# A change to a kernel

A Trainium2 kernel in raw Bass. Each change is traced through the code before it is run; then its result is given, and at the end why.

## The inputs

From the reference program:

~~~python
kernel_name = 'mk_decoder_preln_d1_seqx_r4_06ee3f'
~~~

The reference program's inputs, by name, type and shape:

~~~text
x: float32 [2, 1024, 256]
ctx_1024: float32 [2, 77, 256]
mask_BxS2_ik0: int32 [2, 77]
L0_attn_W_in: float32 [256, 4096]
L0_attn_b_in: float32 [4096]
L0_attn_W_out: float32 [1024, 256]
L0_attn_b_out: float32 [256]
L0_xattn_Wq: float32 [256, 256]
L0_xattn_bq: float32 [256]
L0_xattn_Wk: float32 [256, 256]
L0_xattn_bk: float32 [256]
L0_xattn_Wv: float32 [256, 256]
L0_xattn_bv: float32 [256]
L0_xattn_Wo: float32 [256, 256]
L0_xattn_bo: float32 [256]
L0_ffn_gate_w: float32 [8, 256]
L0_ffn_rms_w: float32 [256]
L0_ffn_W1: float32 [8, 704, 256]
L0_ffn_W2: float32 [8, 704, 256]
L0_ffn_W3: float32 [8, 256, 704]
~~~

## The kernel

This version passes the check below. Parts that the changes do not touch are left out, as marked.

~~~python
from contextlib import ExitStack
import concourse.bass as bass
from concourse import mybir
ALU = mybir.AluOpType
ACT = mybir.ActivationFunctionType
AX = mybir.AxisListType
F32 = mybir.dt.float32
F32R = mybir.dt.float32r
BF16 = mybir.dt.bfloat16
U32 = mybir.dt.uint32
P = 128
B, T, D = 2, 1024, 256
H, DH = 16, 64
DC = D // P
NT = B * T // P
SB = T // P
HALF = T // 2
# ... lines 18 to 28 left out
KC = 77
# ... lines 30 to 33 left out
XROWS = tuple(min(P, XK - P * j) for j in range(XCH))
HEAD0 = tuple(P * j // KC for j in range(XCH))
HEADS = tuple((P * j + XROWS[j] - 1) // KC - HEAD0[j] + 1 for j in range(XCH))
XSLOT = tuple(sum(HEADS[:j]) for j in range(XCH + 1))
LOGITS = ((0, 0, 0, 6), (1, 0, 6, 2), (1, 2, 8, 4), (2, 0, 12, 4))
LBANKS = ((0, 0, 6), (1, 6, 6), (2, 12, 4))
E, DE = 8, 704
NC = -(-DE // P)
DEL = DE - (NC - 1) * P
ET = NT + E
ES = 2 * ET
TT = 2 * P
W_PIECES = 3
NEG = -1e9
C_ID, C_SQ, C_ONES, C_SK, C_HM, C_IOTA, C_UNIT, C_VM, C_W = 0, 128, 256, 320, 322, 330, 338, 339, 339 + XSLOT[-1]
R_TRI, R_ONES, R_POS, R_TILE, R_STEP = 0, P, 2 * P, 3 * P, 3 * P + ES
R_EXCL = R_STEP + SB
R_SIGN, R_TOK = R_EXCL + 9 * E, R_EXCL + 10 * E
R_LANE = R_TOK + NT
R_PAD = R_LANE + 1
R_W = R_PAD + 1
def constants(np):
    c = np.zeros((P, C_W), np.float32)
    c[:, C_ID:C_ID + P] = np.eye(P)
    for h in range(2):
        r = slice(h * DH, (h + 1) * DH)
        c[r, C_SK + h] = 1.0
    c[:, C_SQ:C_SQ + P] = 0.25
    c[:, C_ONES:C_ONES + DH] = 1.0
    c[np.arange(P), C_HM + np.arange(P) // XD] = 1.0
    c[:, C_IOTA:C_IOTA + E] = np.arange(E)
# ... lines 65 to 69 left out
def router_constants(np):
    c = np.zeros((P, R_W), np.float32)
    c[:, R_TRI:R_TRI + P] = np.triu(np.ones((P, P)), 1)
    c[:, R_ONES:R_ONES + P] = 1.0
    c[:, R_POS:R_POS + P] = np.arange(P)
    c[:, R_TILE:R_TILE + ES] = np.arange(ES)
    c[:, R_STEP:R_STEP + SB] = np.arange(SB) * TT
    c[:, R_STEP] = -1.0
    c[:, R_EXCL:R_EXCL + 9 * E] = np.tril(np.ones((9, E)), -1).reshape(-1)
    c[:, R_SIGN:R_SIGN + E - 1] = [(-1) ** k for k in range(E - 1)]
    c[:, R_TOK:R_TOK + NT] = np.arange(NT)
    c[:, R_LANE] = np.arange(P) + 1
    c[:, R_PAD] = np.arange(P) + NT * P + 1
    return c
def program(nc, x, ctx_t, mask, w_in, b_in, w_out, w_x, b_cols, rows_in, gate_w, w1, w2, w3, consts, r_consts, out):
    with ExitStack() as ctx:
        def sb(name, shape, dt=F32):
            return ctx.enter_context(nc.sbuf_tensor(name, shape, dt))
        def psum(name, shape, dt=F32):
            return ctx.enter_context(nc.psum_tensor(name, shape, dt))
        def sem(name):
            return ctx.enter_context(nc.semaphore(name))
        ps_s = psum("ps_s", [P, 2, T])
        ps_o = psum("ps_o", [P, T])
        ps_p = psum("ps_p", [P, T])
        h_t = nc.dram_tensor("h_t", [PAIRS, P, T], F32, kind="Internal").ap()
        y_rows = nc.dram_tensor("y_rows", [NT * P + P, D], F32, kind="Internal").ap()
        acc = nc.dram_tensor("acc", [NT * P + P, D], F32, kind="Internal").ap()
        cst = sb("cst", [P, C_W])
        xn_hi = sb("xn_hi", [P, DC, B * T], F32R)
        xn_lo = sb("xn_lo", [P, DC, B * T], F32R)
        stats = sb("stats", [P, NT, 6])
        mean_var = sb("mean_var", [P, NT, 2])
        std = sb("std", [P, NT])
# ... lines 104 to 123 left out
        wts = sb("wts", [P, 2, SB, T])
# ... lines 125 to 171 left out
        w_full = sb("w_full", [P, 2, NT, E])
# ... lines 173 to 176 left out
        def take(n):
            room_at[0] += n
            return room[:, room_at[0] - n:room_at[0]]
# ... lines 180 to 182 left out
        rc = take(R_W)
# ... lines 184 to 186 left out
        w3_sb = take(2 * W3).rearrange("p (s n d) -> p s n d", s=2, n=NC)
        y_in = qk[:, 0:2 * D].rearrange("p (s d) -> p s d", s=2)
# ... lines 189 to 195 left out
        w3_long = [x[:, W3_AT:W3_AT + (NC - 1) * D].rearrange("p (n d) -> p n d", d=D) for x in (x_hi_flat, x_lo_flat)]
        w3_short = [x[DEL:P, 0:D] for x in wqk_flat]
        h_four = [v[:].rearrange("p (n t) -> p n t", t=TT) for v in (k_hi, k_lo)]
        h_two = [v.rearrange("p (n t) -> p n t", t=TT) for v in wvg_flat]
        h_all = x_sb.rearrange("p n d -> p (n d)")[:, 0:NC * TT].rearrange("p (n t) -> p n t", t=TT)
        s_up = [rinv[:, 0:2 * TT], rinv[:, 2 * TT:4 * TT], qk_sq[:, 0:2 * TT]]
        def h_part(j, n):
            return h_four[j][:, n] if n < 4 else h_two[j][:, n - 4]
        o_sb = norms[:, 0:2 * D].rearrange("p (s d) -> p s d", s=2)
        x_first = [wts[:, 1, a:a + 2, :].rearrange("p a (b d) -> p (a b) d", d=D) for a in (0, 6)]
        zeros = wts[:, 1, 4, 0:D]
        room_at[0] = tile_at
        a17 = take((NT + 1) * E // 2).bitcast(BF16).rearrange("p (n e) -> p n e", e=E)
        sums = take(P).bitcast(BF16)
        over = take(E * SB).rearrange("p (e n) -> p e n", e=E)
        nt_e = take(E)
        ex_t = take(9 * E).rearrange("p (k e) -> p k e", e=E)
        starts = take(9)
        st128 = take(E)
# ... lines 215 to 221 stand in the diff
        flat = (v_aug[:].rearrange("p a b t -> p (a b t)"), vg[:].rearrange("p a t -> p (a t)"))
        oh_lo = [v[:, 0:NT * P // 2].bitcast(BF16).rearrange("p (n s) -> p n s", s=P) for v in flat]
        oh_hi = [v[:, 0:NT * ES].bitcast(BF16).rearrange("p (n j e) -> p n j e", j=2, e=ES) for v in (norms, qk)]
        flat_o, flat_h = (v[:].rearrange("p a t -> p (a t)") for v in (o_step, head_rows))
        OW = 3 * NT * ES // 2
        oh_w = [v.bitcast(BF16).rearrange("p (j n e) -> p j n e", j=3, e=ES) for v in (flat_o[:, 0:OW], flat_h[:, 2 * T - OW:])]
        w_parts = sb("w_parts", [P, 3, 2 * NT], BF16)
        w_rest = sb("w_rest", [P, 2, 2 * NT])
        w_slot = sb("w_slot", [P, ES])
        tok_put = sb("tok_put", [P, 2], U32)
        tab_i = sb("tab_i", [P, 2 * ET + 10], mybir.dt.int32)
        slot_i = sb("slot_i", [P, 2 * NT], U32)
        hl_i = sb("hl_i", [P, 4 * NT], U32)
        tok_i = sb("tok_i", [P, ES], U32)
        tok_now = sb("tok_now", [P, 2], U32)
        names = ("x_in", "xb_in", "cst_in", "c_in", "fill_s", "fill_ok", "xnb_ok", "max8_ok", "at_ok", "stats_ok", "aggr_ok", "std_ok", "rstd_ok", "xn_ok", "tr_ok", "xnt_ok",
# ... lines 238 to 242 left out
                 "ht_in", "ht_odd", "y_mm", "pt_mm", "xt_mm", "avx_mm", "q_mm", "ot_mm", "lg_mm", "out_mm", "yt_mm", "gl_mm",
                 "x1_ok", "st_ok", "mv_ok", "xn2_ok", "xnt2_ok", "ptd_ok", "den_ok", "o_ok", "qt_ok", "ot_ok", "l_ok",
                 "lmax_ok", "x2_ok", "st2_ok", "mv2_ok", "xin_ok", "y_ok", "yt_ok", "gl_ok", "yr_out",
# ... lines 246 to 253 stand in the diff
        C_IN, CTX_IN, CST_IN = 16 * (4 + 1 + 4 + 1 + 1), 16 * 3 * DC, 16 * (1 + 8)
        xn = [wts[:, 0, a:a + 2, :].rearrange("p a (b d) -> p (a b) d", d=D) for a in (0, 6)]
        TILES_AT = 2 * ET + E + 1
        block = ctx.enter_context(nc.Block())
        @block.sync
        def _(sp):
# ... lines 260 to 273 left out
            def store_pair(p):
                sp.wait_ge(S_.x_in, 16)
                sp.wait_ge(S_.h_ok, p + 1)
                sp.dma_start(h_t[bass.ds(p, 1)].rearrange("a p t -> p (a t)"), o_raw[:]).then_inc(S_.h_out, 16)
# ... lines 278 to 280 left out
                    src = b_in[k // 2, (k % 2) * DH:(k % 2 + 1) * DH]
                    sp.dma_start(b_all[h * DH:(h + 1) * DH, k], src).then_inc(S_.cst_in, 16)
            sp.dma_start(x_first[1], x[1].rearrange("(n p) d -> p n d", p=P)).then_inc(S_.xb_in, 16)
            load_vg(0, 0)
            sp.wait_ge(S_.zero_ok, 1)
            sp.dma_start(y_rows[NT * P:], zeros).then_inc(S_.zero_out, 16)
            sp.dma_start(acc[NT * P:], zeros).then_inc(S_.zero_out, 16)
            load_qk(1, 1)
            for k in range(4):
                sp.dma_start(w_x_sb[:, k], w_x[k].rearrange("(c p) n -> p c n", p=P)).then_inc(S_.c_in, 16)
            sp.dma_start(b_qk_x[:], b_cols).then_inc(S_.c_in, 16)
            for k in range(4):
# ... lines 293 to 330 left out
            sp.dma_start(rc, r_consts).then_inc(S_.rc_in, 16)
# ... lines 332 to 335 left out
            def load_tile(src, par):
                sp.dma_start(h_tile[:, par], src).then_inc((S_.ht_in, S_.ht_odd)[par], 16)
            def store_rows(i):
                sp.wait_ge(S_.x_in, 16)
                sp.wait_ge(S_.y_ok, i + 1)
                sp.dma_start(y_rows[bass.ds(i * P, P)], y_n).then_inc(S_.yr_out, 16)
# ... lines 342 to 344 left out
                sp.dma_start(acc[bass.ds(i * P, P)], base_rows).then_inc(S_.ab_out, 16)
            def load_expert(e, slot):
                for k, w in enumerate((w1, w2)):
                    sp.dma_start(w12[:, slot, k], w[bass.ds(e, 1)].rearrange("e (c p) n -> p (e c) n", p=P)).then_inc(S_.e_in, 16)
                sp.dma_start(w3_sb[:, slot, 0:NC - 1], w3[bass.ds(e, 1), 0:(NC - 1) * P].rearrange(
                    "e (n p) d -> p (e n) d", p=P)).then_inc(S_.e_in, 16)
                sp.dma_start(w3_sb[DEL:P, slot, NC - 1], w3[bass.ds(e, 1), (NC - 1) * P:DE].rearrange(
                    "e p d -> p (e d)")).then_inc(S_.e_in, 16)
# ... lines 353 to 379 left out
            tiles = sp.value_load(tab_i[0:1, TILES_AT:TILES_AT + 1], min_val=NT - 3, max_val=ET - 3) + 3
# ... lines 381 to 386 left out
        def _(pe):
# ... lines 388 to 606 left out
            def logits(i, n, m0, m1):
# ... lines 608 to 613 left out
                for m, (bank, at, h, heads) in enumerate(LOGITS[m0:m1], m0):
                    c, h0 = h // HPC, h % HPC
                    rhs = k_blk[:, bass.ds(((i >> 3) & 1) * DC + c, 1), h0:h0 + heads, :].rearrange("p a h k -> p (a h k)")
                    at = (bank % 2) * HALF + at * KC
# ... lines 618 to 620 left out
            def turn_p(i, g, n):
# ... lines 622 to 628 left out
                for j in range(4 * g, min(4 * g + 4, XCH)):
                    at = (g % 2) * HALF + (j % 4) * P
# ... lines 631 to 721 left out
            rank = ps_s[:, 0, 0:(NT + 1) * E]
            a_flat = a17.rearrange("p n e -> p (n e)")
            pe.matmul(rank, sums[:, 0:P], a_flat, start=True, stop=True)
            for j in range(1, NT + 1):
# ... lines 726 to 733 stand in the diff
            def turn_in(k, n):
                for q in (S_.yg_even, S_.yg_odd):
                    pe.wait_ge(q, 16 * (k + 1))
                if n >= 1:
                    pe.wait_ge(S_.ytt_ok, 2 * k)
                for half in range(2):
                    for c in range(DC):
                        mm = pe.transpose(ps_o[:, c * TT + half * P:c * TT + (half + 1) * P], y_in[:, half, c * P:(c + 1) * P], ident)
                mm.then_inc(S_.yt2_mm, 1)
# ... lines 743 to 749 left out
            def up_gate(k, g, n):
                if g == 0:
                    pe.wait_ge(S_.ytt_ok, 2 * k + 2)
                pe.wait_ge(S_.wlo_ok, W_PIECES * k + g + 1)
                if n >= 1:
                    pe.wait_ge(S_.hm_ok, W_PIECES * (k - 1) + g + 1)
                if g < 2:
                    for j in range(2):
                        for kind in range(2):
                            out = ps_s[:, g, kind * HALF + j * TT:kind * HALF + (j + 1) * TT]
                            mm = hidden(k, out, [lambda c, w=w: w[g][:, kind, c, j * P:(j + 1) * P] for w in w_wide])
                else:
                    for kind in range(2):
                        hidden(k, ps_p[:, kind * HALF:kind * HALF + TT], [lambda c, w=w: w[:, kind, c] for w in w_fifth])
                    mm = hidden(k, ps_p[:, TT:2 * TT], [lambda c, w=w: w[:, c].rearrange("p k n -> p (k n)") for w in w_both])
                mm.then_inc(S_.ug_mm, 1)
            def down(k, n):
# ... lines 767 to 773 stand in the diff
                    for at, j in enumerate(order):
                        r = slice(DEL, P) if j == NC - 1 else slice(0, P)
                        h_hi, h_lo = (h_part(v, j)[r, half * P:(half + 1) * P] for v in range(2))
                        w_hi, w_lo = (w3_short if j == NC - 1 else [w[:, j] for w in w3_long])
# ... lines 778 to 801 stand in the diff
            tiles = pe.value_load(tab_i[0:1, TILES_AT:TILES_AT + 1], min_val=NT - 3, max_val=ET - 3) + 3
            turn_in(0, 0)
            expert_tile(0, 0)
            expert_tile(1, 1)
# ... lines 806 to 812 stand in the diff
            dve.memset(eps_d[:], EPS_D)
            dve.memset(eps_ln[:], EPS_LN)
# ... lines 815 to 853 left out
            def copy_q(n):
# ... lines 855 to 857 left out
                dve.tensor_scalar(q32[:], ps_p[:], bias(0, n), -2.0, ALU.add, ALU.mult).then_inc(S_.q_ok, 1)
            def copy_k(n):
# ... lines 860 to 863 left out
                dve.tensor_scalar(k32[:], src, bias(1, n), None, ALU.add).then_inc(S_.k_cp, 1)
# ... lines 865 to 877 left out
            def copy_k2(n):
                dve.wait_ge(S_.k2_mm, n + 1)
                dve.tensor_copy(k2[:], ps_o[:, 0:NB] if isinstance(n, int) and n == 0 else ps_s[:, 0, 0:NB]).then_inc(S_.k2_ok, 1)
            def copy_vt(n):
                dve.wait_ge(S_.v_proj, n + 1)
                dve.tensor_scalar(v_t[:], ps_p[:], bias(2, n), None, ALU.add).then_inc(S_.vt_ok, 1)
# ... lines 884 to 934 left out
            def context():
# ... lines 936 to 958 left out
                for b in range(B):
                    for j in range(XCH):
                        rows, at = XROWS[j], slice(XSLOT[j], XSLOT[j + 1])
# ... lines 962 to 1061 left out
            def mask_max(i, n):
                m = mask_f[:, bass.ds((i >> 3) & 1, 1), :]
                def mask(r):
# ... lines 1065 to 1068 left out
                    at = (bank % 2) * HALF
# ... lines 1070 to 1189 left out
            dve.tensor_tensor(a17[:, 0:NT], w_full[:, 0], w_full[:, 1], ALU.add).then_inc(S_.a_ok, 1)
            dve.wait_ge(S_.pe_ok, 1)
            dve.tensor_scalar(pw[:, 2], pw[:, 1], 1.0, None, ALU.add).then_inc(S_.pw_ok, 1)
# ... lines 1193 to 1195 left out
            dve.tensor_tensor(pw[:, 4], pw[:, 3], pw[:, 1], ALU.mult).then_inc(S_.pw_ok, 1)
            dve.wait_ge(S_.rc_in, 16)
            dve.wait_ge(S_.rank_mm, 1)
            dve.tensor_tensor(over, ps_s[:, 0, NT * E:(NT + 1) * E].unsqueeze(2).broadcast_to([P, E, SB]),
                              rc[:, R_STEP:R_STEP + SB].unsqueeze(1).broadcast_to([P, E, SB]), ALU.is_gt).then_inc(S_.rt_ok, 1)
            dve.wait_ge(S_.rt_ok, 1)
            dve.tensor_reduce(nt_e, over, AX.X, ALU.add).then_inc(S_.rt_ok, 1)
            dve.wait_ge(S_.rt_ok, 2)
            dve.tensor_tensor(ex_t, nt_e.unsqueeze(1).broadcast_to([P, 9, E]),
                              rc[:, R_EXCL:R_EXCL + 9 * E].rearrange("p (k e) -> p k e", e=E), ALU.mult).then_inc(S_.rt_ok, 1)
            dve.wait_ge(S_.rt_ok, 3)
# ... lines 1207 to 1233 stand in the diff
            dve.tensor_scalar(hl_i[:, 2 * NT:], slot_i[:], P - 1, None, ALU.bitwise_and).then_inc(S_.hl_ok, 1)
            dve.wait_ge(S_.hl_ok, 1)
# ... lines 1236 to 1261 stand in the diff
            dve.wait_ge(S_.wp_ok, 1)
            dve.tensor_tensor(w_rest[:, 0], w_all, w_parts[:, 0], ALU.subtract).then_inc(S_.wp_ok, 1)
            dve.wait_ge(S_.wp_ok, 2)
# ... lines 1265 to 1270 stand in the diff
                dve.tensor_tensor(one_hot, rc[:, R_TILE:R_TILE + ES].unsqueeze(1).broadcast_to([P, NT, ES]),
                                  hl_f[:, k * NT:(k + 1) * NT].unsqueeze(2).broadcast_to([P, NT, ES]),
                                  ALU.is_equal).then_inc(S_.wp_ok, 1)
                dve.wait_ge(S_.wp_ok, 5 + 2 * k)
                for j in (1, 2):
                    q = dve.tensor_tensor(oh_w[k][:, j], one_hot,
                                          w_parts[:, j, k * NT:(k + 1) * NT].unsqueeze(2).broadcast_to([P, NT, ES]), ALU.mult)
                q.then_inc(S_.wp_ok, 1)
                dve.wait_ge(S_.wp_ok, 6 + 2 * k)
# ... lines 1280 to 1286 stand in the diff
                    dve.wait_ge(S_.wslot_ok, j)
                    dve.tensor_tensor(w_slot[:], w_slot[:], part[:, j], ALU.add).then_inc(S_.wslot_ok, 1)
            def raw_parts(slot, g):
                raw12 = w12[:, bass.ds(slot, 1)].rearrange("p s k c n -> p (s k) c n")
                if g < 2:
                    return ((raw12[:, :, :, g * TT:(g + 1) * TT], [w[g] for w in w_wide]),)
                return ((raw12[:, :, :, 4 * P:5 * P], w_fifth), (raw12[:, :, :, 5 * P:], [w.rearrange("p c k n -> p k c n") for w in w_both]))
            def low_parts(k, slot, g):
                dve.wait_ge(S_.whi_ok, W_PIECES * k + g + 1)
                for raw12, (hi, lo) in raw_parts(slot, g):
                    low = dve.tensor_tensor(lo, raw12, hi.bitcast(F32), ALU.subtract)
                low.then_inc(S_.wlo_ok, 1)
            def low_down(k, slot):
                dve.wait_ge(S_.w3h_ok, k + 1)
                raw3 = w3_sb[:, bass.ds(slot, 1)].rearrange("p s n d -> p (s n) d")
                dve.tensor_tensor(w3_long[1], raw3[:, 0:NC - 1], w3_long[0].bitcast(F32), ALU.subtract)
                dve.tensor_tensor(w3_short[1], raw3[DEL:P, NC - 1], w3_short[0].bitcast(F32), ALU.subtract).then_inc(S_.w3l_ok, 1)
            def slot_of(k):
                return dve.value_load(tab_i[0:1, bass.ds(ET + k, 1)], min_val=0, max_val=1)
            def copy_in(k):
                dve.wait_ge(S_.yt2_mm, k + 1)
                hi, lo = (y[:, bass.ds(k & 1, 1)].rearrange("p a c t -> p (a c t)") for y in (y_hi, y_lo))
                dve.tensor_copy(hi, ps_o[:, 0:HALF]).then_inc(S_.ytt_ok, 1)
                dve.wait_ge(S_.ytt_ok, 2 * k + 1)
                dve.tensor_tensor(lo, ps_o[:, 0:HALF], hi.bitcast(F32), ALU.subtract).then_inc(S_.ytt_ok, 1)
            def gated(k, g, n):
                dve.wait_ge(S_.silu_ok, W_PIECES * k + g + 1)
                if n >= 1:
                    dve.wait_ge(S_.hlo_ok, 2 * (k - 1) + (2 if g == 2 else 1))
                if g < 2:
                    dve.tensor_tensor(h_all[:, 2 * g:2 * g + 2].rearrange("p n t -> p (n t)"), s_up[g], ps_s[:, g, HALF:],
                                      ALU.mult).then_inc(S_.hm_ok, 1)
                else:
                    dve.tensor_tensor(h_all[:, 4], s_up[2][:, 0:TT], ps_p[:, HALF:HALF + TT], ALU.mult)
                    dve.tensor_tensor(h_all[DEL:P, 5], s_up[2][DEL:P, TT:], ps_p[DEL:P, TT:2 * TT], ALU.mult).then_inc(S_.hm_ok, 1)
            def low_hidden(k, part):
                dve.wait_ge(S_.hh_ok, 2 * k + part + 1)
# ... lines 1324 to 1332 stand in the diff
                    low_parts(k + 1, slot_next, 0)
                if n == 1:
                    read_slot_weights()
                gated(k, 1, n)
                if not last:
# ... lines 1338 to 1353 stand in the diff
            weigh_slots(0)
            expert_tile(0, 0)
            expert_tile(1, 1)
            tiles = dve.value_load(tab_i[0:1, TILES_AT:TILES_AT + 1], min_val=NT - 3, max_val=ET - 3) + 3
            with dve.Fori(2, tiles - 1) as k:
# ... lines 1359 to 1361 left out
        def _(act):
# ... lines 1363 to 1367 left out
            def turned_high(k):
# ... lines 1369 to 1371 left out
                act.activation(xn_hi[:, c, n * HALF:(n + 1) * HALF], src, ACT.Copy).then_inc(S_.xh_ok, 1)
# ... lines 1373 to 1380 left out
            act.activation(k_hi[:], k_step[:], ACT.Copy).then_inc(S_.hi_ok, 1)
            def chunk(start, end):
                return wts[:, :, start:end, :].rearrange("p h b t -> p h (b t)")
            def rows_log(n):
# ... lines 1385 to 1387 left out
                act.activation(rinv[:], ps_p[:], ACT.Ln, bias=eps_d[:, 0:1]).then_inc(S_.rln_ok, 1)
            def rows_inverse(n):
                act.wait_ge(S_.rln_ok, n + 1)
                act.activation(rinv[:], rinv[:], ACT.Exp, scale=-1.0).then_inc(S_.r_ok, 1)
# ... lines 1392 to 1398 left out
            def weights(n, first):
                act.preload_act_table_set("natural_log_exp_and_others")
                for c, (start, end) in enumerate(LOGS):
# ... lines 1402 to 1404 left out
                    act.activation(chunk(start, end), chunk(start, end), ACT.Exp, scale=-2.0).then_inc(S_.w_ok, 1)
# ... lines 1406 to 1416 left out
            def probs_t(i, g, n):
# ... lines 1418 to 1421 left out
                act.activation(p_t[:, j0:j1, :].rearrange("p j t -> p (j t)"), ps_p[:, 0:(j1 - j0) * P],
                               ACT.Copy).then_inc(S_.pta_ok, 1)
            def rstd_of(i, src, dst, scale, eps, logged, ready):
                act.activation(dst, src, ACT.Ln, bias=eps[:, 0:1], scale=scale).then_inc(logged, 1)
                act.wait_ge(logged, i + 1)
                act.activation(dst, dst, ACT.Exp, scale=-0.5).then_inc(ready, 1)
# ... lines 1428 to 1462 left out
            def silu(k, g, n):
                act.wait_ge(S_.ug_mm, W_PIECES * k + g + 1)
                if n >= 1:
                    act.wait_ge(S_.hm_ok, W_PIECES * (k - 1) + g + 1)
                if g < 2:
                    act.activation(s_up[g], ps_s[:, g, 0:HALF], ACT.Silu).then_inc(S_.silu_ok, 1)
                else:
                    act.activation(s_up[2][:, 0:TT], ps_p[:, 0:TT], ACT.Silu)
                    act.activation(s_up[2][DEL:P, TT:], ps_p[0:DEL, TT:2 * TT], ACT.Silu).then_inc(S_.silu_ok, 1)
            def high_parts(k, slot, g, n):
                if n >= 1:
                    act.wait_ge(S_.ug_mm, W_PIECES * (k - 1) + g + 1)
                raw12 = w12[:, bass.ds(slot, 1)].rearrange("p s k c n -> p (s k) c n")
                if g < 2:
                    high = act.activation(w_wide[0][g], raw12[:, :, :, g * TT:(g + 1) * TT], ACT.Copy)
                else:
                    act.activation(w_fifth[0], raw12[:, :, :, 4 * P:5 * P], ACT.Copy)
                    high = act.activation(w_both[0].rearrange("p c k n -> p k c n"), raw12[:, :, :, 5 * P:], ACT.Copy)
                high.then_inc(S_.whi_ok, 1)
            def high_down(k, slot, n):
                if n >= 1:
                    act.wait_ge(S_.w3_mm, k)
                raw3 = w3_sb[:, bass.ds(slot, 1)].rearrange("p s n d -> p (s n) d")
                act.activation(w3_long[0], raw3[:, 0:NC - 1], ACT.Copy)
                act.activation(w3_short[0], raw3[DEL:P, NC - 1], ACT.Copy).then_inc(S_.w3h_ok, 1)
            def high_hidden(k, part, n):
                act.wait_ge(S_.hm_ok, W_PIECES * k + (3 if part else 2))
# ... lines 1490 to 1511 stand in the diff
                    high_parts(k + 1, slot_next, 0, 1)
                silu(k, 1, n)
                if not last:
# ... lines 1515 to 1538 stand in the diff
            def split_w(n, raw, hi, lo, landed, done, projected, width):
                pool.wait_ge(landed, 16 * DC * (n + 1))
                if not (isinstance(n, int) and n == 0):
# ... lines 1542 to 1547 left out
                w.then_inc(done, 1)
                pool.wait_ge(done, 2 * n + 1)
                for c in range(DC):
                    w = pool.tensor_tensor(out_lo[:, c], src[:, c], out_hi[:, c].bitcast(F32), ALU.subtract)
                w.then_inc(done, 1)
# ... lines 1553 to 1556 left out
            def square_q(n, turned):
# ... lines 1558 to 1560 left out
                pool.tensor_tensor(q_sq(n)[:], q32[:], q32[:], ALU.mult).then_inc(S_.sqq_ok, 1)
            def square_k(n):
# ... lines 1563 to 1565 left out
                pool.tensor_tensor(k_sq[:], k32[:], k32[:], ALU.mult).then_inc(S_.sqk_ok, 1)
            def add_block(n, b):
# ... lines 1568 to 1573 left out
                pool.tensor_tensor(acc_w[:, 0], acc_w[:, 0], wts[:, 0, b], ALU.add).then_inc(S_.add_ok, 1)
            def gate_rows(n):
# ... lines 1576 to 1578 left out
                pool.tensor_tensor(g, g, rinv[:], ALU.mult).then_inc(S_.gr_ok, 1)
# ... lines 1580 to 1614 left out
            def step(t, s1=True, s2=True, s4=True):
                if s4:
# ... lines 1617 to 1619 left out
                    pool.tensor_tensor(x2, x2s, xin, ALU.add).then_inc(S_.base_ok, 1)
                if s2:
                    for r, (_, h, heads) in enumerate(LBANKS):
                        pool.wait_ge(S_.lmax_ok, 3 * t + r - 2)
                        pool.tensor_tensor(lg[:, h:h + heads, :], lg[:, h:h + heads, :],
                                           lmax[:, h:h + heads].unsqueeze(2).broadcast_to([P, heads, KC]), ALU.subtract).then_inc(S_.sub_ok, 1)
                if s1:
                    x1 = x_sb[:, bass.ds(t, 1), :].rearrange("p a d -> p (a d)")
                    pool.wait_ge(S_.xn2_ok, t + 1)
                    pool.tensor_tensor(x1, x1s, brow[:, 2], ALU.add).then_inc(S_.x1b_ok, 1)
            for t in range(4):
                step(t, s2=t >= 1, s4=t >= 3)
            with pool.Fori(4, NT) as t:
# ... lines 1633 to 1690 stand in the diff
    import numpy as np
    import concourse.bacc as bacc
    from concourse.bass_utils import run_bass_kernel_spmd
    a = np.asarray
# ... lines 1695 to 1718 left out
~~~

## The check

Each version is built for the chip and then run in the instruction-level simulator with its race detector on. The run must end, and the outputs must be finite and agree with the reference within bounds. A version can fail by a data race, a semaphore race, a deadlock, NaN or inf, wrong values, a read of memory that it has not written, or a refusal by the build. The simulator fills memory that was never written with NaN and refuses most reads of bytes that still belong to an earlier tile.

## Change 1, to the kernel above

~~~diff
--- before.py
+++ after.py
@@ -215,7 +215,7 @@
         past = take(ET * (E - 1)).rearrange("p (i e) -> p i e", e=E - 1)
         tab_f = take(2 * ES)
         base = take(NT * E).rearrange("p (n e) -> p n e", e=E)
-        pick = take(NT * E).rearrange("p (n e) -> p n e", e=E)
+        pick = take(2 * NT * E).rearrange("p (n e) -> p n e", e=E)
         slot_f = take(2 * NT)
         hl_f = take(4 * NT)
         assert room_at[0] <= tile_at + H // 2 * D
@@ -246,8 +246,8 @@
                  "pta_ok", "lr1", "r1_ok", "lr2", "r2_ok", "ms_ok", "lr3", "r3_ok", "exp_ok",
                  "x1b_ok", "sub_ok", "base_ok", "top_ok", "ctx_in", "topf_ok", "dlt_ok", "pe_ok", "pw_ok", "wlo_ok",
                  "rc_in", "oh_ok", "a_ok", "rank_mm", "rt_ok", "tab_ok", "slot_ok", "hl_ok", "oh2_ok", "tok_mm", "tok_ok",
-                 "e_in", "now_first", "now_even", "now_odd", "yg_even", "yg_odd", "yt2_mm", "ytt_ok", "ug_mm", "silu_ok", "hm_ok", "hh_ok", "hlo_ok",
-                 "w3h_ok", "w3l_ok", "w3_mm", "o_ok2", "os_even", "os_odd", "put_first", "put_even", "put_odd", "zero_ok", "zero_out", "ab_out", "wp_ok", "ohw_ok", "wslot_mm", "wslot_ok", "done")
+                 "e_in", "now_first", "now_next", "yg_even", "yg_odd", "yt2_mm", "ytt_ok", "ug_mm", "silu_ok", "hm_ok", "hh_ok", "hlo_ok",
+                 "w3h_ok", "w3l_ok", "w3_mm", "o_ok2", "os_even", "os_odd", "put_ok", "zero_ok", "zero_out", "ab_out", "wp_ok", "ohw_ok", "wslot_mm", "wslot_ok", "done")
         s = {n: sem(n) for n in names}
         S_ = type("Sems", (), s)
         ident = cst[:, C_ID:C_ID + P]
@@ -726,8 +726,9 @@
                 mm = pe.matmul(rank[:, j * E:], sums[:, P:2 * P], a_flat[:, 0:(NT + 1 - j) * E], start=False,
                                stop=True, skip_group_check=True)
             mm.then_inc(S_.rank_mm, 1)
-            pe.wait_ge(S_.oh2_ok, 1)
             for r in range(2 * NT):
+                if r % NT == 0:
+                    pe.wait_ge(S_.oh2_ok, r // NT + 1)
                 mm = pe.matmul(ps_s[:, 0, 512:512 + 2 * ES], oh_lo[r // NT][:, r % NT],
                                oh_hi[r // NT][:, r % NT].rearrange("p j e -> p (j e)"), start=r == 0, stop=r == 2 * NT - 1)
             mm.then_inc(S_.tok_mm, 1)
@@ -767,7 +768,7 @@
                 pe.wait_ge(S_.hlo_ok, 2 * k + 2)
                 pe.wait_ge(S_.w3l_ok, k + 1)
                 if n >= 1:
-                    pe.wait_ge(S_.o_ok2, 2 * k)
+                    pe.wait_ge(S_.o_ok2, k)
                 for half in range(2):
                     out = ps_o[:, HALF + half * D:HALF + (half + 1) * D]
                     order = [*range(NC)] if half == 0 else [NC - 1, *range(NC - 1)]
@@ -778,24 +779,37 @@
                         for m, (h, w) in enumerate(((h_hi, w_hi), (h_hi, w_lo), (h_lo, w_hi))):
                             mm = pe.matmul(out, h, w, start=at == m == 0, stop=m == 2 and at == NC - 1)
                 mm.then_inc(S_.w3_mm, 1)
+            def down_last(k):
+                banks = ps_o[:, 0:D], ps_o[:, HALF:HALF + D]
+                pe.wait_ge(S_.o_ok2, k)
+                for part, chunks in enumerate((range(0, 4), range(4, NC))):
+                    pe.wait_ge(S_.hm_ok, W_PIECES * k + 2 + part)
+                    for half in range(2):
+                        for j in chunks:
+                            r = slice(DEL, P) if j == NC - 1 else slice(0, P)
+                            mm = pe.matmul(banks[half], h_all[r, j, half * P:(half + 1) * P], w3_sb[r, (E - 1) % 2, j],
+                                           start=j == 0, stop=j == NC - 1)
+                        if part:
+                            mm.then_inc(S_.w3_mm, 1)
             def slot_weights():
+                pe.wait_ge(S_.hm_ok, W_PIECES)
                 for k in range(2):
                     pe.wait_ge(S_.ohw_ok, k + 1)
                     for n in range(NT):
-                        mm = pe.matmul(ps_o[:, HALF:HALF + 3 * ES], oh_lo[k][:, n], oh_w[k][:, :, n],
+                        mm = pe.matmul(ps_p[:, HALF + TT:HALF + TT + 3 * ES], oh_lo[k][:, n], oh_w[k][:, :, n],
                                        start=k == n == 0, stop=k == 1 and n == NT - 1)
                 mm.then_inc(S_.wslot_mm, 1)
             def expert_tile(k, n, last=False):
                 up_gate(k, 0, n)
                 if not last:
                     turn_in(k + 1, n + 1)
+                up_gate(k, 1, n)
                 if n == 1:
                     slot_weights()
-                up_gate(k, 1, n)
                 if n >= 1:
-                    if n == 1:
-                        pe.wait_ge(S_.wslot_ok, 3)
                     down(k - 1, n - 1)
+                if n == 1:
+                    pe.wait_ge(S_.wslot_ok, 3)
                 up_gate(k, 2, n)
             pe.wait_ge(S_.tab_ok, 1)
             pe.wait_ge(S_.gl_ok, NT)
@@ -806,7 +820,7 @@
             with pe.Fori(2, tiles - 1) as k:
                 expert_tile(k, 2)
             expert_tile(tiles - 1, 2, last=True)
-            down(tiles - 1, 2)
+            down_last(tiles - 1)
         @block.vector
         def _(dve):
             dve.memset(zeros, 0.0).then_inc(S_.zero_ok, 1)
@@ -1207,27 +1221,15 @@
             dve.tensor_reduce(starts, ex_t, AX.X, ALU.add).then_inc(S_.rt_ok, 1)
             dve.wait_ge(S_.rt_ok, 4)
             dve.tensor_scalar(st128, starts[:, 0:E], float(TT), None, ALU.mult).then_inc(S_.rt_ok, 1)
-            dve.tensor_tensor(past, rc[:, R_TILE:R_TILE + ET].unsqueeze(2).broadcast_to([P, ET, E - 1]),
-                              starts[:, 1:E].unsqueeze(1).broadcast_to([P, ET, E - 1]), ALU.is_ge).then_inc(S_.rt_ok, 1)
             dve.wait_ge(S_.rt_ok, 5)
             dve.tensor_tensor(base, ps_s[:, 0, 0:NT * E].rearrange("p (n e) -> p n e", e=E),
                               st128.unsqueeze(1).broadcast_to([P, NT, E]), ALU.add).then_inc(S_.rt_ok, 1)
+            dve.wait_ge(S_.rt_ok, 6)
+            dve.tensor_tensor(pick.rearrange("p (k n) e -> p k (n e)", k=2), w_full[:].rearrange("p k n e -> p k (n e)"),
+                              base.rearrange("p n e -> p (n e)").unsqueeze(1).broadcast_to([P, 2, NT * E]), ALU.mult).then_inc(S_.rt_ok, 1)
             dve.wait_ge(S_.rt_ok, 7)
-            dve.tensor_reduce(tab_f[:, 0:ET], past, AX.X, ALU.add).then_inc(S_.rt_ok, 1)
-            dve.tensor_tensor(pick, w_full[:, 0], base, ALU.mult).then_inc(S_.rt_ok, 1)
-            dve.wait_ge(S_.rt_ok, 9)
-            dve.tensor_scalar(tab_f[:, 0:ET], tab_f[:, 0:ET], 1.0, 64.0, ALU.add, ALU.mult)
-            dve.tensor_tensor(past, past, rc[:, R_SIGN:R_SIGN + E - 1].unsqueeze(1).broadcast_to([P, ET, E - 1]), ALU.mult)
-            dve.tensor_reduce(slot_f[:, 0:NT], pick, AX.X, ALU.add).then_inc(S_.rt_ok, 1)
-            dve.wait_ge(S_.rt_ok, 10)
-            dve.tensor_reduce(tab_f[:, ET:2 * ET], past, AX.X, ALU.add)
-            dve.tensor_copy(tab_f[:, 2 * ET:2 * ET + 9], starts)
-            dve.tensor_scalar(tab_f[:, TILES_AT:TILES_AT + 1], starts[:, E:E + 1], -3.0, None, ALU.add)
-            dve.tensor_tensor(pick, w_full[:, 1], base, ALU.mult).then_inc(S_.rt_ok, 1)
-            dve.wait_ge(S_.rt_ok, 11)
-            dve.tensor_reduce(slot_f[:, NT:], pick, AX.X, ALU.add).then_inc(S_.rt_ok, 1)
-            dve.tensor_copy(tab_i[:], tab_f[:, 0:2 * ET + 10]).then_inc(S_.tab_ok, 1)
-            dve.wait_ge(S_.rt_ok, 12)
+            dve.tensor_reduce(slot_f, pick, AX.X, ALU.add).then_inc(S_.rt_ok, 1)
+            dve.wait_ge(S_.rt_ok, 8)
             dve.tensor_copy(slot_i[:], slot_f).then_inc(S_.slot_ok, 1)
             dve.wait_ge(S_.slot_ok, 1)
             dve.tensor_scalar(hl_i[:, 0:2 * NT], slot_i[:], P.bit_length() - 1, None, ALU.logical_shift_right)
@@ -1236,26 +1238,14 @@
             dve.tensor_copy(hl_f, hl_i[:]).then_inc(S_.hl_ok, 1)
             dve.wait_ge(S_.hl_ok, 2)
             for k in range(2):
-                q = dve.tensor_tensor(oh_hi[k][:, :, 0], rc[:, R_TILE:R_TILE + ES].unsqueeze(1).broadcast_to([P, NT, ES]),
-                                      hl_f[:, k * NT:(k + 1) * NT].unsqueeze(2).broadcast_to([P, NT, ES]), ALU.is_equal)
-            q.then_inc(S_.hl_ok, 1)
-            for k in range(2):
+                dve.tensor_tensor(oh_hi[k][:, :, 0], rc[:, R_TILE:R_TILE + ES].unsqueeze(1).broadcast_to([P, NT, ES]),
+                                  hl_f[:, k * NT:(k + 1) * NT].unsqueeze(2).broadcast_to([P, NT, ES]), ALU.is_equal).then_inc(S_.hl_ok, 1)
                 dve.tensor_tensor(oh_lo[k], rc[:, R_POS:R_POS + P].unsqueeze(1).broadcast_to([P, NT, P]),
                                   hl_f[:, (2 + k) * NT:(3 + k) * NT].unsqueeze(2).broadcast_to([P, NT, P]), ALU.is_equal)
-            dve.wait_ge(S_.hl_ok, 3)
-            for k in range(2):
+                dve.wait_ge(S_.hl_ok, 3 + k)
                 dve.tensor_tensor(oh_hi[k][:, :, 1], oh_hi[k][:, :, 0],
                                   rc[:, R_TOK:R_TOK + NT].unsqueeze(2).broadcast_to([P, NT, ES]), ALU.mult)
-                q = dve.tensor_scalar(oh_hi[k][:, :, 0], oh_hi[k][:, :, 0], rc[:, R_LANE:R_LANE + 1], None, ALU.mult)
-            q.then_inc(S_.oh2_ok, 1)
-            dve.wait_ge(S_.tok_mm, 1)
-            dve.tensor_scalar(tab_f[:, 0:ES], ps_s[:, 0, 512 + ES:512 + 2 * ES], float(P), -1.0, ALU.mult, ALU.add)
-            dve.tensor_scalar(tab_f[:, ES:2 * ES], ps_s[:, 0, 512:512 + ES], 0.0, rc[:, R_PAD:R_PAD + 1],
-                              ALU.is_equal, ALU.mult).then_inc(S_.tok_ok, 1)
-            dve.wait_ge(S_.tok_ok, 1)
-            dve.tensor_tensor(tab_f[:, 0:ES], tab_f[:, 0:ES], tab_f[:, ES:2 * ES], ALU.add).then_inc(S_.tok_ok, 1)
-            dve.wait_ge(S_.tok_ok, 2)
-            dve.tensor_tensor(tok_i[:], tab_f[:, 0:ES], ps_s[:, 0, 512:512 + ES], ALU.add).then_inc(S_.tok_ok, 1)
+                dve.tensor_scalar(oh_hi[k][:, :, 0], oh_hi[k][:, :, 0], rc[:, R_LANE:R_LANE + 1], None, ALU.mult).then_inc(S_.oh2_ok, 1)
             w_all = pw[:, 3:5].rearrange("p k n -> p (k n)")
             dve.wait_ge(S_.pw_ok, 3)
             dve.tensor_copy(w_parts[:, 0], w_all).then_inc(S_.wp_ok, 1)
@@ -1265,6 +1255,28 @@
             dve.tensor_copy(w_parts[:, 1], w_rest[:, 0]).then_inc(S_.wp_ok, 1)
             dve.wait_ge(S_.wp_ok, 3)
             dve.tensor_tensor(w_parts[:, 2], w_rest[:, 0], w_parts[:, 1], ALU.subtract).then_inc(S_.wp_ok, 1)
+            dve.wait_ge(S_.tok_mm, 1)
+            dve.tensor_scalar(tab_f[:, 0:ES], ps_s[:, 0, 512 + ES:512 + 2 * ES], float(P), -1.0, ALU.mult, ALU.add)
+            dve.tensor_scalar(tab_f[:, ES:2 * ES], ps_s[:, 0, 512:512 + ES], 0.0, rc[:, R_PAD:R_PAD + 1],
+                              ALU.is_equal, ALU.mult).then_inc(S_.tok_ok, 1)
+            dve.wait_ge(S_.tok_ok, 1)
+            dve.tensor_tensor(tab_f[:, 0:ES], tab_f[:, 0:ES], tab_f[:, ES:2 * ES], ALU.add).then_inc(S_.tok_ok, 1)
+            dve.wait_ge(S_.tok_ok, 2)
+            dve.tensor_tensor(tok_i[:], tab_f[:, 0:ES], ps_s[:, 0, 512:512 + ES], ALU.add).then_inc(S_.tok_ok, 1)
+            dve.tensor_tensor(past, rc[:, R_TILE:R_TILE + ET].unsqueeze(2).broadcast_to([P, ET, E - 1]),
+                              starts[:, 1:E].unsqueeze(1).broadcast_to([P, ET, E - 1]), ALU.is_ge).then_inc(S_.rt_ok, 1)
+            dve.wait_ge(S_.tok_ok, 3)
+            dve.wait_ge(S_.rt_ok, 9)
+            dve.tensor_reduce(tab_f[:, 0:ET], past, AX.X, ALU.add).then_inc(S_.rt_ok, 1)
+            dve.wait_ge(S_.rt_ok, 10)
+            dve.tensor_scalar(tab_f[:, 0:ET], tab_f[:, 0:ET], 1.0, 64.0, ALU.add, ALU.mult)
+            dve.tensor_tensor(past, past, rc[:, R_SIGN:R_SIGN + E - 1].unsqueeze(1).broadcast_to([P, ET, E - 1]), ALU.mult).then_inc(S_.rt_ok, 1)
+            dve.tensor_copy(tab_f[:, 2 * ET:2 * ET + 9], starts)
+            dve.tensor_scalar(tab_f[:, TILES_AT:TILES_AT + 1], starts[:, E:E + 1], -3.0, None, ALU.add)
+            dve.wait_ge(S_.rt_ok, 11)
+            dve.tensor_reduce(tab_f[:, ET:2 * ET], past, AX.X, ALU.add).then_inc(S_.rt_ok, 1)
+            dve.wait_ge(S_.rt_ok, 12)
+            dve.tensor_copy(tab_i[:], tab_f[:, 0:2 * ET + 10]).then_inc(S_.tab_ok, 1)
             def weigh_slots(k):
                 dve.wait_ge(S_.hl_ok, 2)
                 one_hot = oh_w[k][:, 0]
@@ -1280,7 +1292,7 @@
                 dve.tensor_tensor(one_hot, one_hot, w_parts[:, 0, k * NT:(k + 1) * NT].unsqueeze(2).broadcast_to([P, NT, ES]),
                                   ALU.mult).then_inc(S_.ohw_ok, 1)
             def read_slot_weights():
-                part = ps_o[:, HALF:HALF + 3 * ES].rearrange("p (j e) -> p j e", j=3)
+                part = ps_p[:, HALF + TT:HALF + TT + 3 * ES].rearrange("p (j e) -> p j e", j=3)
                 dve.wait_ge(S_.wslot_mm, 1)
                 dve.tensor_copy(w_slot[:], part[:, 0]).then_inc(S_.wslot_ok, 1)
                 for j in (1, 2):
@@ -1324,9 +1336,8 @@
                 hi, lo = (h_four, h_two)[part]
                 dve.tensor_tensor(lo, h_all[:, 4 * part:min(4 * part + 4, NC)], hi.bitcast(F32), ALU.subtract).then_inc(S_.hlo_ok, 1)
             def expert_tile(k, n, last=False):
-                slot = slot_of(k)
                 if not last:
-                    slot_next = slot_of(k + 1)
+                    slot, slot_next = slot_of(k), slot_of(k + 1)
                 gated(k, 0, n)
                 if not last:
                     copy_in(k + 1)
@@ -1338,16 +1349,16 @@
                     low_parts(k + 1, slot_next, 1)
                 if n == 0:
                     weigh_slots(1)
-                low_hidden(k, 0)
+                if not last:
+                    low_hidden(k, 0)
                 gated(k, 2, n)
-                low_down(k, slot)
-                low_hidden(k, 1)
                 if not last:
+                    low_down(k, slot)
+                    low_hidden(k, 1)
                     low_parts(k + 1, slot_next, 2)
+            for g in range(W_PIECES):
+                low_parts(0, 0, g)
             dve.wait_ge(S_.tab_ok, 1)
-            slot = slot_of(0)
-            for g in range(W_PIECES):
-                low_parts(0, slot, g)
             dve.wait_ge(S_.ab_out, 16 * NT)
             dve.memset(h_all[0:DEL, 5], 0.0)
             copy_in(0)
@@ -1490,22 +1501,25 @@
                 if n >= 1:
                     act.wait_ge(S_.w3_mm, k)
                 act.activation((h_four, h_two)[part][0], h_all[:, 4 * part:min(4 * part + 4, NC)], ACT.Copy).then_inc(S_.hh_ok, 1)
-            def copy_out(k, n):
+            def copy_out(k, n, last=False):
                 act.wait_ge(S_.w3_mm, k + 1)
                 act.wait_ge(S_.wslot_ok, 3)
                 for half in range(2):
+                    at = half * HALF if last else HALF + half * D
+                    if last and half:
+                        act.wait_ge(S_.w3_mm, k + 2)
                     if n >= 1:
                         act.wait_ge((S_.os_even, S_.os_odd)[half], 16 * k)
-                    act.activation(o_sb[:, half], ps_o[:, HALF + half * D:HALF + (half + 1) * D], ACT.Copy,
-                                   scale=w_slot[:, bass.ds(2 * k + half, 1)]).then_inc(S_.o_ok2, 1)
+                    o = act.activation(o_sb[:, half], ps_o[:, at:at + D], ACT.Copy,
+                                   scale=w_slot[:, bass.ds(2 * k + half, 1)])
+                o.then_inc(S_.o_ok2, 1)
             def slot_of(k):
                 return act.value_load(tab_i[0:1, bass.ds(ET + k, 1)], min_val=0, max_val=1)
             def count_of(k):
                 return act.value_load(tab_i[0:1, bass.ds(k, 1)], min_val=64, max_val=64 * E)
             def expert_tile(k, n, last=False):
-                slot = slot_of(k)
                 if not last:
-                    slot_next, count = slot_of(k + 1), count_of(k + 1)
+                    slot, slot_next, count = slot_of(k), slot_of(k + 1), count_of(k + 1)
                 silu(k, 0, n)
                 if not last:
                     act.wait_ge(S_.e_in, count)
@@ -1515,24 +1529,24 @@
                     high_parts(k + 1, slot_next, 1, 1)
                 if n >= 1:
                     copy_out(k - 1, n - 1)
-                high_hidden(k, 0, n)
+                if not last:
+                    high_hidden(k, 0, n)
                 silu(k, 2, n)
-                high_down(k, slot, n)
-                high_hidden(k, 1, n)
                 if not last:
+                    high_down(k, slot, n)
+                    high_hidden(k, 1, n)
                     high_parts(k + 1, slot_next, 2, 1)
-            act.wait_ge(S_.tab_ok, 1)
-            slot = slot_of(0)
             act.wait_ge(S_.e_in, 64)
             for g in range(W_PIECES):
-                high_parts(0, slot, g, 0)
+                high_parts(0, 0, g, 0)
+            act.wait_ge(S_.tab_ok, 1)
             expert_tile(0, 0)
             expert_tile(1, 1)
             tiles = act.value_load(tab_i[0:1, TILES_AT:TILES_AT + 1], min_val=NT - 3, max_val=ET - 3) + 3
             with act.Fori(2, tiles - 1) as k:
                 expert_tile(k, 2)
             expert_tile(tiles - 1, 2, last=True)
-            copy_out(tiles - 1, 2)
+            copy_out(tiles - 1, 2, last=True)
         @block.gpsimd
         def _(pool):
             unit = cst[:, C_UNIT:C_UNIT + 1].broadcast_to([P, T])
@@ -1633,58 +1647,45 @@
                 step(t)
             for t in range(NT, NT + 3):
                 step(t, s1=False, s2=t <= NT)
-            def fetch(k, par, n):
-                i = 2 * k + par
-                q = (S_.yg_even, S_.yg_odd)[par]
-                now = (S_.now_even, S_.now_odd)[par] if n else S_.now_first
+            def fetch_tile(k, now, nth):
                 pool.wait_ge(S_.tok_ok, 3)
-                if n >= 1:
-                    pool.wait_ge(q, 16 * k)
+                if not (isinstance(k, int) and k == 0):
+                    for q in (S_.yg_even, S_.yg_odd):
+                        pool.wait_ge(q, 16 * k)
                     pool.wait_ge(S_.yt2_mm, k)
-                pool.tensor_copy(tok_now[:, par:par + 1], tok_i[:, bass.ds(i, 1)]).then_inc(now, 1)
+                pool.tensor_copy(tok_now[:], tok_i[:, bass.ds(2 * k, 2)]).then_inc(now, 1)
                 pool.wait_ge(S_.slot_ok, 1)
-                pool.wait_ge(now, k if n else par + 1)
-                pool.indirect_dma_start(out=y_in[:, par], out_offset=None, in_=y_rows,
-                                        in_offset=bass.IndirectOffsetOnAxis(ap=tok_now[:, par:par + 1], axis=0)).then_inc(q, 16)
-            def put(k, par, first=False):
-                i = 2 * k + par
-                now = S_.put_first if first else (S_.put_even, S_.put_odd)[par]
-                pool.wait_ge(S_.o_ok2, i + 1)
-                if par:
-                    pool.wait_ge(S_.os_even, 16 * (k + 1))
-                if not first:
-                    pool.wait_ge(S_.os_odd, 16 * k)
-                    if not par:
-                        pool.wait_ge(S_.os_even, 16 * k)
-                pool.tensor_copy(tok_put[:, par:par + 1], tok_i[:, bass.ds(i, 1)]).then_inc(now, 1)
+                pool.wait_ge(now, nth)
+                for half, q in enumerate((S_.yg_even, S_.yg_odd)):
+                    pool.indirect_dma_start(out=y_in[:, half], out_offset=None, in_=y_rows,
+                                            in_offset=bass.IndirectOffsetOnAxis(ap=tok_now[:, half:half + 1], axis=0)).then_inc(q, 16)
+            def put_tile(nth):
+                if not (isinstance(nth, int) and nth == 1):
+                    for q in (S_.os_even, S_.os_odd):
+                        pool.wait_ge(q, 16 * (nth - 1))
+                pool.tensor_copy(tok_put[:], tok_i[:, bass.ds(2 * nth - 2, 2)]).then_inc(S_.put_ok, 1)
                 pool.wait_ge(S_.slot_ok, 1)
-                pool.wait_ge(now, par + 1 if first else k)
-                pool.indirect_dma_start(out=acc, out_offset=bass.IndirectOffsetOnAxis(ap=tok_put[:, par:par + 1], axis=0),
-                                        in_=o_sb[:, par], in_offset=None,
-                                        compute_op=ALU.add).then_inc((S_.os_even, S_.os_odd)[par], 16)
+                pool.wait_ge(S_.put_ok, nth)
+                pool.wait_ge(S_.o_ok2, nth)
+                for half, q in enumerate((S_.os_even, S_.os_odd)):
+                    pool.indirect_dma_start(out=acc, out_offset=bass.IndirectOffsetOnAxis(ap=tok_put[:, half:half + 1], axis=0),
+                                            in_=o_sb[:, half], in_offset=None, compute_op=ALU.add).then_inc(q, 16)
             pool.wait_ge(S_.zero_out, 32)
             pool.wait_ge(S_.yr_out, 16 * NT)
-            fetch(0, 0, 0)
-            fetch(0, 1, 0)
+            fetch_tile(0, S_.now_first, 1)
             pool.wait_ge(S_.tab_ok, 1)
             tiles = pool.value_load(tab_i[0:1, TILES_AT:TILES_AT + 1], min_val=NT - 3, max_val=ET - 3) + 3
             pool.wait_ge(S_.ab_out, 16 * NT)
-            def fetch_tile(k):
-                for half in range(2):
-                    fetch(k, half, 1)
-            def put_tile(k, first=False):
-                for half in range(2):
-                    put(k, half, first)
-            fetch_tile(1)
-            fetch_tile(2)
-            fetch_tile(3)
-            put_tile(0, True)
-            with pool.Fori(4, tiles) as k:
-                fetch_tile(k)
-                put_tile(k - 3)
-            put_tile(tiles - 3)
+            fetch_tile(1, S_.now_first, 2)
+            fetch_tile(2, S_.now_first, 3)
+            fetch_tile(3, S_.now_next, 1)
+            put_tile(1)
+            with pool.Fori(2, tiles - 2) as nth:
+                fetch_tile(nth + 2, S_.now_next, nth)
+                put_tile(nth)
             put_tile(tiles - 2)
             put_tile(tiles - 1)
+            put_tile(tiles)
 def kernel(x, ctx_1024, mask_BxS2_ik0, L0_attn_W_in, L0_attn_b_in, L0_attn_W_out, L0_attn_b_out,
            L0_xattn_Wq, L0_xattn_bq, L0_xattn_Wk, L0_xattn_bk, L0_xattn_Wv, L0_xattn_bv, L0_xattn_Wo, L0_xattn_bo,
            L0_ffn_gate_w, L0_ffn_rms_w, L0_ffn_W1, L0_ffn_W2, L0_ffn_W3):
~~~

### Trace

1. The diff, hunk by hunk.
 - `pick` grows from NT*E to 2*NT*E = 256 words, shifting `slot_f` and `hl_f`.
 - Names: `now_even`/`now_odd` become `now_next`; `put_first/even/odd` become `put_ok`.
 - PE waits `oh2_ok` once per half of the token matmuls; `down` waits `o_ok2 >= k`.
 - New `down_last` reads `h_all` and `w3_sb` in F32 and writes both banks of `ps_o`.
 - `slot_weights` moves to `ps_p[:, 768:912]` and after `up_gate(k, 1)`; the `wslot_ok` wait moves before `up_gate(k, 2)`.
 - DVE routing: one `pick` multiply and one reduce; `past`, `tab_f` and `tab_i` come after `tok_i`; one-hots go half by half; `w_parts` precedes the `tok_mm` wait.
 - `read_slot_weights` reads `ps_p`. The last tile skips splitting. Tile 0 weight splitting precedes the `tab_ok` wait on DVE and ACT.
 - `copy_out` increments `o_ok2` once per tile.
 - Pool: `fetch_tile` and `put_tile` handle two halves each; loop is `Fori(2, tiles - 2)`.

2. Space for `pick`. From `tile_at`: 68+128+64+8+72+9+8+168+96+128+256+32+64 = 1101 words, against the assert's H//2*D = 2048. The printed takes fit with room.

3. `rt_ok` counts. over 1, nt_e 2, ex_t 3, starts 4, st128 5, base 6, pick 7, slot_f 8, past 9, tab_f low 10, signed past 11, tab_f high 12. The waits are 5, 6, 7, 8, 9, 10, 11, 12 in that order, each before its reader. The `pick` shapes are [P,2,128] on all three operands, and the reduce gives 32 values into `slot_f`, k-major as before.

4. Does the late table overwrite `tab_f` while `tok_i` still reads it? `tok_i` raises `tok_ok` to 3, and `dve.wait_ge(S_.tok_ok, 3)` stands before the first table reduce. The 9 `starts` go to 48..56 and the tile count to 57, inside the 58 columns of `tab_i`. `past` is overwritten only after wait 10, when its first reduce is done.

5. One-hots. `hl_ok` goes 2, 3, 4 with waits 3 and 4. `oh2_ok` reaches 1 after half 0, 2 after half 1; the increment sits on the last DVE write of each half, and the VectorE queue is strict FIFO. PE waits 1 at r=0 and 2 at r=16. PE reads `oh_lo[0]`, `oh_hi[0]` while DVE writes the other pair, in different tensors. PE writes ps_s bank 1; the DVE reads of that bank follow `tok_mm`.

6. Slot weights in `ps_p`. ES = 48, so 144 columns from 768 to 912 stay in bank 1. `up_gate(0, 2)` used 512:768 of that bank. Could the start flag or write meet its reader? `pe.wait_ge(S_.hm_ok, W_PIECES)` needs 3, which only `gated(0, 2)` reaches, and that is the reader. `up_gate(1, 2)` writes the bank again after `wslot_ok` 3, the third read. DVE waits for `wslot_mm` before `gated(1, 1)`; PE reaches it after `up_gate(1, 1)`, which needs `wlo_ok` 5 and `hm_ok` 2, both from tile 0. No cycle.

7. `down_last(tiles-1)`. Is slot (E-1)%2 = 1 right? `c[:, R_STEP] = -1.0` makes every expert count at least one tile, so the last tile belongs to expert 7 and seven alternating signs sum to 1. The w3 bytes landed: ACT waited `e_in` for this tile's count before `high_parts`, and PE has since waited on `wlo_ok`. `h_all` chunks 0..3 need `hm_ok` 3k+2 and chunks 4, 5 need 3k+3, as waited. Chunk 5 uses partitions 64..127 on both operands. `ps_o[:, 0:D]` was last read by `copy_in`, covered by the `ytt_ok` wait in `up_gate`; the other bank by `o_ok2 >= k`. `w3_mm` goes to tiles, then tiles+1; `copy_out` waits k+1 and k+2. The two groups are in different banks, so neither start clears the other's bits.

8. Early tile 0 splitting. Expert 0's sign sum is 0, so slot 0 is right. The destinations `w_wide`, `w_fifth`, `w_both` are defined in omitted lines. Which earlier readers they displace cannot be traced here; no fault is claimed.

9. Skipped splitting on the last tile. `gated(tiles-1)` waits `hlo_ok` up to 2(k-1)+2, supplied by tile k-1. `down_last` waits on neither `hlo_ok` nor `w3l_ok`. Nothing printed waits for the skipped counts.

10. Fetch counts. `now_first` 1, 2, 3 for tiles 0, 1, 2; `now_next` 1 for tile 3; the loop at nth=2 fetches tile 4 with count 2; last nth = tiles-3 fetches tiles-1. `y_in` and `tok_now` reuse is held by `yg_*` 16k and `yt2_mm` k. Puts run 1, 2..tiles-3, then three more, total tiles.

11. Deadlock between fetch and put? put 2 stands behind fetch 4, which needs `turn_in(3)`, in PE tile 2 ahead of `down(1)`. ACT's `copy_out(1)` needs only put 1, which sits behind fetch 3 and `turn_in(2)` in tile 1. `copy_out(2)` in tile 3 needs put 2, already released. The chain moves on.

12. Put ordering. `o_ok2` nth comes from `copy_out(nth-1)`, its increment on the second half. `tok_put` and `o_sb` reuse is held by `os_*`. Removed with the old `put`: `if par: pool.wait_ge(S_.os_even, 16 * (k + 1))`. It made half 1's accumulate follow half 0's landing. The new loop issues both `compute_op=ALU.add` scatters into `acc` with no wait between. Could they touch the same row? Real tokens of one expert tile are distinct. Padding slots take `R_PAD` = p + NT*P + 1, then -1 from the token arithmetic, giving row 2048 + p in either half. An expert whose last tile holds c < 128 tokens pads lanes c..127 of half 0 and all of half 1, so lane 127 of both halves names row 2175. With 4096 assignments over 8 experts, some remainder at or below 127 is very likely.

13. Does anything order those two? Both come from the Pool queue, but the Trainium skill's page "DMA: Bandwidth & Descriptors" says two DMAs on the same engine or queue are not ordered, and warns that an accumulate reads its destination and writes it later, so an overlapping accumulate must wait for the earlier semaphore. The next `os_even` wait comes only at the next tile's put. The conflict stays open, at the first padded tile at the latest, or at put 1 if scatters are judged over the whole of `acc`.

14. Weighing. Values would probably survive: padded rows are scratch and real rows are disjoint within a tile. The race detector is the likely judge, and the two unordered read-modify-writes of `acc` are the one unclosed place in printed lines. Counts, banks and deadlock paths close. The forecast is a data race on `acc`; the residual doubt is whether the detector holds same-queue scatters apart.

Verdict before the run: it fails with a data race (chance of passing: 35 in 100).

### Result

The version failed with a data race.

~~~text
RaceCondition: Single-core race (core 0)
READ(acc) without proper synchronization with prior op WRITE(acc) that updates os_even to 64, but this READ only waited on os_even >= 48. Both are SDMA packets (numbered per (queue, engine) ring, over the whole run, in the order their producers registered them): prior is packet #20 on SWDGE queue 0 (qPoolDynamic) engine 7; current is packet #21 on SWDGE queue 0 (qPoolDynamic) engine 7: same ring (engine 7), but no packet from #20 up to (not including) #21 carries DMB, and a bit on the later packet itself orders nothing before it. Remedy: DMB on the earlier packet (or one between them) if the p [cut]
Prior Instruction I-5732 :  PL DMACopy out=[dt.float32@acc_set:[[256, 2176], [1, 256]]] in=[dt.float32@norms_set:[[1024, 128], [1, 256]], dt.uint32@tok_put_set:[[2, 128], [1, 1]], R[Pool_last_index_5730]] queue=qPoolDynamic mode=Copy oob_is_err=True cce_op=AluOpType.add single_packet=False ant_dge_precooked=False  update:S[os_even]+=16
Current Instruction I-5735 :  PL DMACopy out=[dt.float32@acc_set:[[256, 2176], [1, 256]]] in=[dt.float32@norms_set+256:[[1024, 128], [1, 256]], dt.uint32@tok_put_set+1:[[2, 128], [1, 1]], R[Pool_last_index_5733]] queue=qPoolDynamic mode=Copy oob_is_err=True cce_op=AluOpType.add single_packet=False ant_dge_precooked=False  update:S[os_odd]+=16
~~~

## Trying a fix

Steps 12 and 13 found this. I-5732 (`os_even` to 64) and I-5735 (half 1, `os_even >= 48` waited) are the two scatters of `put_tile` at `nth` 4, on engine 7's ring. The remedy text is cut. Half 1 needs a wait for `16 * nth`.

~~~diff
--- before.py
+++ after.py
@@ -1669,4 +1669,6 @@
                 pool.wait_ge(S_.o_ok2, nth)
                 for half, q in enumerate((S_.os_even, S_.os_odd)):
+                    if half:
+                        pool.wait_ge(S_.os_even, 16 * nth)
                     pool.indirect_dma_start(out=acc, out_offset=bass.IndirectOffsetOnAxis(ap=tok_put[:, half:half + 1], axis=0),
                                             in_=o_sb[:, half], in_offset=None, compute_op=ALU.add).then_inc(q, 16)
~~~

Half 0 of put `nth` brings `os_even` to exactly `16 * nth`, so half 1's read of `acc` follows its landed write. The `os_odd` wait at the next put already orders half 1 before later scatters. The awaited DMA is issued just before, so no cycle arises, and the merged index copy stays. The remaining risk is a fault in `down_last` or the last `copy_out`, which the race may have hidden; both traced clean. Chance of passing: 86 in 100.

The patched version passed the check.

The run confirms that half 1's `os_even` wait for `16 * nth` closes the race, and that the later code such as `down_last` passes with it; the patched version was not run on a chip. The patch cures the fault. It gives up the overlap of the two scatters of a tile, also where their rows are disjoint, and keeps the merged index copy and the single `o_ok2` count.

## Why change 1 failed

The rule is the one in the Trainium skill's "DMA: Bandwidth & Descriptors": an accumulate reads its destination and writes it later, so another accumulate on the same bytes must wait for the first one's semaphore. Within one ring a read after an earlier write is not ordered. Before the change, `if par: pool.wait_ge(S_.os_even, 16 * (k + 1))` supplied that wait.

On a chip the adds really are unordered, but padding slots match no one-hot, so their weight is 0 and a lost addend is zero; real rows within a tile are distinct. The output should survive; not run.

The trace in hindsight. The forecast was right. Steps 12 and 13 decided it. Step 13 is false in "at the first padded tile at the latest": a last tile with 128 to 255 tokens pads half 1 only, so the overlap needs a tile with at most 127 tokens, as step 12 itself said. The result settles step 13's "or at put 1" and step 14's residual doubt: puts 1 to 3 went unreported, put 4 was flagged, and two packets on the same ring did not count as ordered. That put 4 was a tile with at most 127 tokens is likely, since the message names no rows. Step 8 rested on left-out definitions and claimed nothing; the patched version passed with that early splitting in place. Steps 10 and 11, on the fetch counts and on the chain between fetch and put, hold, and the added wait does not disturb them.

To carry over. When a wait between an accumulating DMA and another DMA on the same tensor is removed, compute the bytes each can name, padding slots included. If both can name the same bytes and the earlier one writes them, the later one must be issued after the earlier one's full semaphore count, or the bytes must be made disjoint, here by separate padding rows.
